# A change to a kernel

A Trainium2 kernel in Tile for eight cores. Each change is traced through the code before it is run; then its result is given, and at the end why.

## The kernel

This version passes the check below. Lines that stand in the diff are not repeated here, as marked.

~~~python
import concourse.bass as bass
from concourse import mybir
BF = mybir.dt.bfloat16
F32 = mybir.dt.float32
ACTF = mybir.ActivationFunctionType
OP = mybir.AluOpType
# ... lines 7 to 16 stand in the diff
        self.ins, self.out = ins, outs[0]
    def run(self):
# ... lines 19 to 264 stand in the diff
~~~

## The check

Each version is built for the chip and then run in the instruction-level simulator with its race detector on. The run must end, and the outputs must be finite and agree with the reference within bounds. A version can fail by a data race, a semaphore race, a deadlock, NaN or inf, wrong values, a read of memory that it has not written, or a refusal by the build. The simulator fills memory that was never written with NaN and refuses most reads of bytes that still belong to an earlier tile. Tile gives a tile its slot at its first write; tiles of one tag take their slots in the order in which the code first writes them, while other ready work may be reordered; a deadlock over slots is found when the kernel is built.

## Change 1, to the kernel above

~~~diff
--- before.py
+++ after.py
@@ -7,10 +7,103 @@
 AX = mybir.AxisListType
 GROUPS = [list(range(8))]
 SHARD = ("core_a", "core_b", "hbm")
-T = 512
-NT = 4
+EPS = 1e-5
 def input_shard_spec():
     return {"L0_attn_x": (SHARD, None, None)}
+class Bank:
+    def __init__(self, idx):
+        self.idx, self.free_at = idx, 0.0
+class PT:
+    def __init__(self, cls, shape, dtype, nm):
+        self.cls, self.shape, self.dtype, self.nm = cls, shape, dtype, nm
+        self.left, self.bank, self.t, self.end = 0, None, None, 0.0
+    def __getitem__(self, k):
+        return self.t[k]
+class Op:
+    def __init__(self, alts, due, deps, alloc, uses, nm):
+        self.alts, self.due, self.alloc, self.uses, self.nm = alts, due, alloc, uses, nm
+        self.deps = [d for d in deps if d is not None]
+        self.start = self.end = self.eng = None
+        self.nleft, self.succ = 0, []
+class Sched:
+    LAT = {"PE": 0.2, "ACT": 0.152, "DVE": 0.15, "POOL": 0.1}
+    SAME = {"PE": 0.0, "ACT": 0.1, "DVE": 0.127, "POOL": 0.1}
+    def __init__(self, classes):
+        self.ops = []
+        self.classes = {c: [Bank(i) for i in idx] for c, idx in classes.items()}
+    def op(self, eng, dur, due, fn, deps=(), alloc=None, uses=(), nm="", alt=None):
+        alts = {eng: (dur, fn, 0.0)}
+        if alt:
+            alts[alt[0]] = alt[1:]
+        uses = list(uses) + ([alloc] if alloc else [])
+        o = Op(alts, due, deps, alloc, uses, nm)
+        for p in uses:
+            p.left += 1
+        self.ops.append(o)
+        return o
+    def run(self, make):
+        ops = self.ops
+        for i, o in enumerate(ops):
+            o.i = i
+            o.deps = [d for d in o.deps if d is not None]
+            o.nleft = len(o.deps)
+            for d in o.deps:
+                d.succ.append(o)
+        free = {e: 0.0 for e in self.LAT}
+        cand = {o.i: o for o in ops if o.nleft == 0}
+        order = []
+        while cand:
+            best = None
+            for e in free:
+                opts = []
+                for o in cand.values():
+                    if e not in o.alts:
+                        continue
+                    dur, fn, pen = o.alts[e]
+                    r = pen
+                    for d in o.deps:
+                        r = max(r, d.end + pen + (self.SAME[e] if d.eng == e else self.LAT[d.eng]))
+                    bank = None
+                    if o.alloc is not None:
+                        fs = [b for b in self.classes[o.alloc.cls] if b.free_at is not None]
+                        if not fs:
+                            continue
+                        bank = min(fs, key=lambda b: b.free_at)
+                        r = max(r, bank.free_at)
+                    opts.append((r, o, bank, dur))
+                if not opts:
+                    continue
+                t = max(free[e], min(x[0] for x in opts))
+                r, o, bank, dur = min((x for x in opts if x[0] <= t + 1e-9), key=lambda x: (x[1].due, x[1].i))
+                if best is None or (t, o.due) < (best[0], best[2].due):
+                    best = (t, e, o, bank, dur)
+            assert best is not None, "stuck"
+            t, e, o, bank, dur = best
+            o.start, o.end, o.eng = t, t + dur, e
+            free[e] = o.end
+            if o.alloc is not None:
+                o.alloc.bank = bank
+                bank.free_at = None
+            for p in o.uses:
+                p.left -= 1
+                p.end = max(p.end, o.end + self.LAT[e])
+                if p.left == 0:
+                    p.bank.free_at = p.end
+            del cand[o.i]
+            order.append(o)
+            for s in o.succ:
+                s.nleft -= 1
+                if s.nleft == 0:
+                    cand[s.i] = s
+        assert len(order) == len(ops)
+        order.sort(key=lambda o: o.start)
+        self.order = order
+        for o in order:
+            if o.alloc is not None:
+                o.alloc.t = make(o.alloc)
+            fn = o.alts[o.eng][1]
+            if fn is not None:
+                fn()
 class Kernel:
     def __init__(self, tc, ins, outs):
         self.tc, self.nc = tc, tc.nc
@@ -19,246 +112,424 @@
         tc = self.tc
         with (
             tc.sbuf_pool(name="const", bufs=1) as self.const,
-            tc.sbuf_pool(name="work", bufs=2) as self.work,
-            tc.sbuf_pool(name="hid", bufs=4) as self.hid,
-            tc.sbuf_pool(name="sc", bufs=6) as self.scp,
-            tc.psum_pool(name="pg", bufs=2) as self.pg,
-            tc.psum_pool(name="pu", bufs=2) as self.pu,
-            tc.psum_pool(name="pacc", bufs=1) as self.pacc,
-            tc.psum_pool(name="pa", bufs=3) as self.pa,
+            tc.sbuf_pool(name="work", bufs=1) as self.work,
+            tc.psum_pool(name="ps", bufs=1) as self.ps,
         ):
-            self.body()
-    def body(self):
-        self.load()
-        self.constants()
-        xn1 = [None, None]
-        x1 = [None, None]
-        x2 = [None, None]
-        xn1[0] = self.layernorm(self.x[0], "A")
-        self.attn_weights()
-        acc = self.ffn(xn1[0])
-        xn1[1] = self.layernorm(self.x[1], "B")
-        x1[0] = self.residual(acc, self.x[0])
-        x2[0], xn3 = self.attention(0, x1[0])
-        acc = self.ffn(xn1[1])
-        x1[1] = self.residual(acc, self.x[1])
-        x2[1], xn3b = self.attention(1, x1[1])
-        acc = self.ffn(xn3)
-        self.finish(0, acc, x2[0])
-        acc = self.ffn(xn3b)
-        self.finish(1, acc, x2[1])
+            self.load()
+            with tc.manual_schedule():
+                self.body()
     def load(self):
-        nc, ins = self.nc, self.ins
-        x = ins["L0_attn_x"]
-        self.x = []
-        for h in range(2):
-            t = self.const.tile([128, NT, 128], BF, name=f"x{h}")
-            self.x.append(t)
-        src = x.rearrange("b (h c p) e -> (b h) p c e", h=2, c=NT, p=128)
-        nc.sync.dma_start(out=self.x[0][:], in_=src[0])
+        nc, ins, const = self.nc, self.ins, self.const
+        x = ins["L0_attn_x"].rearrange("b (c p i) e -> p (b c) i e", c=4, i=2)
+        self.x = const.tile([128, 4, 2, 128], BF, name="x")
         wg, wu, wd = ins["L0_ffn_Wg"], ins["L0_ffn_Wu"], ins["L0_ffn_Wd"]
-        self.wg = self.const.tile([128, 8, 512], BF, name="wg")
-        self.wu = self.const.tile([128, 8, 512], BF, name="wu")
-        self.wd = self.const.tile([128, 8, 4, 128], BF, name="wd")
-        self.wa = self.const.tile([128, 4, 128], BF, name="wa")
-        self.bo = self.const.tile([128, 128], F32, name="bo")
-        self.bo_b = self.const.tile([128, 128], BF, name="bo_b")
+        self.wg = const.tile([128, 8, 512], BF, name="wg")
+        self.wu = const.tile([128, 8, 512], BF, name="wu")
+        self.wd = const.tile([128, 8, 4, 128], BF, name="wd")
+        self.wa = const.tile([128, 4, 128], BF, name="wa")
+        self.bo = const.tile([128, 128], BF, name="bo")
+        nc.sync.dma_start(out=self.x[:, 0:1], in_=x[:, 0:1])
         for k, (a, b) in enumerate([(0, 1), (1, 2), (2, 4), (4, 8)]):
-            nc.scalar.dma_start(out=self.wg[:, a:b], in_=wg[a:b].rearrange("e h f -> h e f"))
+            e1 = nc.scalar if k == 0 else nc.sync
+            e1.dma_start(out=self.wg[:, a:b], in_=wg[a:b].rearrange("e h f -> h e f"))
             nc.sync.dma_start(out=self.wu[:, a:b], in_=wu[a:b].rearrange("e h f -> h e f"))
-            nc.gpsimd.dma_start(out=self.wd[:, a:b], in_=wd[a:b].rearrange("e (c f) h -> f e c h", f=128))
-            if k == 0:
-                nc.sync.dma_start(out=self.x[1][:], in_=src[1])
-                for i, nm in enumerate(["Wq", "Wk", "Wv", "Wo"]):
-                    nc.gpsimd.dma_start(out=self.wa[:, i], in_=ins["L0_attn_" + nm][:, :])
-                nc.gpsimd.dma_start(out=self.bo_b[:], in_=ins["L0_attn_bo"][:].partition_broadcast(128))
+            nc.sync.dma_start(out=self.wd[:, a:b], in_=wd[a:b].rearrange("e (f k) h -> f e k h", k=4))
+            if k == 1:
+                nc.sync.dma_start(out=self.x[:, 1:2], in_=x[:, 1:2])
+        nc.sync.dma_start(out=self.x[:, 2:4], in_=x[:, 2:4])
+        for i, nm in enumerate(["Wq", "Wk", "Wv", "Wo"]):
+            nc.sync.dma_start(out=self.wa[:, i], in_=ins["L0_attn_" + nm][:, :])
+        nc.sync.dma_start(out=self.bo[:], in_=ins["L0_attn_bo"][:].partition_broadcast(128))
     def constants(self):
         nc, const = self.nc, self.const
+        warm = const.tile([128, 512], BF, name="warm")
+        nc.vector.memset(warm[:], 0.0)
         ident = const.tile([128, 128], F32, name="ident")
         nc.vector.memset(ident[:], 1.0)
         nc.gpsimd.affine_select(out=ident[:], in_=ident[:], compare_op=OP.is_equal, fill=0.0,
                                 base=0, pattern=[[-1, 128]], channel_multiplier=1)
+        self.neghalf = const.tile([128, 4], F32, name="neghalf")
+        nc.vector.memset(self.neghalf[:], -0.5)
+        tl = const.tile([128, 4], BF, name="tl")
+        nc.scalar.activation(tl[:], self.neghalf[:], ACTF.Silu)
         self.identb = const.tile([128, 128], BF, name="identb")
         nc.vector.tensor_copy(self.identb[:], ident[:])
-        self.neghalf = const.tile([128, NT], F32, name="neghalf")
-        nc.vector.memset(self.neghalf[:], -0.5)
+        wp = self.ps.tile([128, 512], F32, tag="wp", name="wp", offset=7 * 2048)
+        for _ in range(10):
+            nc.tensor.matmul(wp[:], lhsT=warm[:, 0:128], rhs=warm[:], start=True, stop=True)
         self.qmask = const.tile([128, 4], F32, name="qmask")
-        nc.vector.tensor_reduce(out=self.qmask[:], in_=ident[:].rearrange("p (j h d) -> p h j d", j=4, h=4),
-                                axis=AX.XY, op=OP.add)
+        self.kmask = const.tile([128, 4], F32, name="kmask")
+        self.bdm = const.tile([128, 144], F32, name="bdm")
+        self.tri = const.tile([128, 4, 128], BF, name="tri")
+        self.vaug = [const.tile([128, 2, 16, 9], BF, name=f"vaug{q}") for q in range(4)]
         bd = const.tile([128, 16], F32, name="bd")
-        nc.vector.tensor_reduce(out=bd[:], in_=ident[:].rearrange("p (h d) -> p h d", d=8), axis=AX.X, op=OP.add)
-        self.bdm = const.tile([128, 16, 9], F32, name="bdm")
-        nc.vector.tensor_copy(self.bdm[:], bd[:].unsqueeze(2).broadcast_to([128, 16, 9]))
-        self.vaug = []
-        for h in range(2):
-            v = const.tile([128, NT, 16, 9], BF, name=f"vaug{h}")
-            nc.gpsimd.memset(v[:], 1.0)
-            self.vaug.append(v)
-        self.S = None
+        def masks():
+            nc.vector.tensor_reduce(out=self.qmask[:], in_=ident[:].rearrange("p (j h d) -> p h j d", j=4, h=4),
+                                    axis=AX.XY, op=OP.add)
+            nc.vector.tensor_reduce(out=self.kmask[:], in_=ident[:].rearrange("p (j r) -> p j r", j=4),
+                                    axis=AX.X, op=OP.add)
+        def blocks():
+            nc.vector.tensor_reduce(out=bd[:], in_=ident[:].rearrange("p (h d) -> p h d", d=8), axis=AX.X, op=OP.add)
+            nc.vector.tensor_copy(self.bdm[:].rearrange("p (h n) -> p h n", n=9),
+                                  bd[:].unsqueeze(2).broadcast_to([128, 16, 9]))
+        def pool():
+            nc.gpsimd.memset(self.tri[:], 1.0)
+            nc.gpsimd.affine_select(out=self.tri[:], in_=self.tri[:], compare_op=OP.is_ge, fill=0.0, base=0,
+                                    pattern=[[0, 4], [1, 128]], channel_multiplier=-1)
+            for v in self.vaug:
+                nc.gpsimd.memset(v[:], 1.0)
+        S = self.S
+        S.op("DVE", 0.41, 10.0, masks, nm="masks")
+        S.op("DVE", 0.35, 12.0, blocks, nm="blocks")
+        S.op("POOL", 2.2, 8.0, pool, nm="poolconst")
+    def layernorm(self, x, dst, due, deps, nm, natural=False, fast=False):
+        nc, work, S = self.nc, self.work, self.S
+        st = work.tile([128, 2, 6], F32, name="st" + nm)
+        mv = work.tile([128, 2, 2], F32, name="mv" + nm)
+        rs = work.tile([128, 2], F32, name="rs" + nm)
+        xn = work.tile([128, 2, 128], BF, name="xn" + nm)
+        ps = PT("a", [128, 2, 128], BF, "lnps")
+        def stats():
+            for i in range(2):
+                nc.vector.bn_stats(out=st[:, i], in_=x[:, i])
+            for i in range(2):
+                nc.vector.bn_aggr(out=mv[:, i], in_=st[:, i])
+        def rstd():
+            nc.gpsimd.tensor_scalar_add(rs[:], mv[:, :, 1], EPS)
+            nc.gpsimd.tensor_tensor(out=rs[:], in0=rs[:], in1=self.neghalf[:, 0:2], op=OP.pow)
+        def norm(eng):
+            def go():
+                for i in range(2):
+                    eng.tensor_scalar(out=xn[:, i], in0=x[:, i], scalar1=mv[:, i, 0:1], scalar2=rs[:, i:i + 1],
+                                      op0=OP.subtract, op1=OP.mult)
+            return go
+        def tr():
+            for i in range(2):
+                nc.tensor.transpose(ps[:, i], xn[:, i], self.identb[:])
+        def evac():
+            if natural:
+                nc.scalar.copy(dst.rearrange("e (p i) -> e i p", i=2), ps[:])
+            elif fast:
+                nc.vector.tensor_copy(dst, ps[:].rearrange("e i p -> e (i p)"))
+            else:
+                nc.scalar.copy(dst, ps[:].rearrange("e i p -> e (i p)"))
+        a = S.op("DVE", 0.72, due, stats, deps, nm="stats" + nm)
+        b = S.op("POOL", 0.95, due, rstd, [a], nm="rstd" + nm)
+        c = S.op("DVE", 0.5, due, norm(nc.vector), [b], nm="xn" + nm,
+                 alt=None if fast else ("POOL", 0.55, norm(nc.gpsimd), 0.3))
+        d = S.op("PE", 0.14, due, tr, [c], alloc=ps, nm="tr" + nm)
+        return S.op("DVE" if fast else "ACT", 0.264, due, evac, [d], uses=[ps], nm="xnT" + nm)
+    STEP = 0.92
+    LAG = 6
+    HB = 20
+    SB = 7
+    def T(self, s):
+        return s * self.STEP
+    def ffn_blocks(self, blocks):
+        nc, S, work = self.nc, self.S, self.work
+        self.h = {}
+        self.sl = {}
+        mults, downs = [], []
+        n = 0
+        for b, (T, rhs, rdeps, done) in enumerate(blocks):
+            m = 512 // T
+            nt = T // 128
+            steps = 32 // m
+            acc = PT("acc", [128, nt, 128], F32, "acc")
+            first_due, last_due = self.T(n), self.T(n + steps)
+            dlist = []
+            for s in range(steps):
+                g = PT("f", [128, m, T], F32, "g")
+                u = PT("f", [128, m, T], F32, "u")
+                due = self.T(n)
+                def mm(w, p, s=s, m=m, rhs=rhs):
+                    for t in range(m):
+                        j = s * m + t
+                        lhsT = w[:, j // 4].rearrange("p (f k) -> p k f", k=4)[:, j % 4]
+                        nc.tensor.matmul(p[:, t], lhsT=lhsT, rhs=rhs, start=True, stop=True)
+                def silu(n=n, g=g, m=m, T=T):
+                    self.sl[n] = work.tile([128, m, T], BF, tag=f"s{n % self.SB}", name="s")
+                    nc.scalar.activation(self.sl[n][:], g[:], ACTF.Silu)
+                def mult(n=n, u=u, m=m, T=T):
+                    self.h[n] = work.tile([128, m, T], BF, tag=f"h{n % self.HB}", name="h")
+                    nc.vector.tensor_tensor(out=self.h[n][:], in0=u[:], in1=self.sl[n][:], op=OP.mult)
+                def down(n=n, s=s, m=m, nt=nt, acc=acc):
+                    for t in range(m):
+                        j = s * m + t
+                        for c in range(nt):
+                            nc.tensor.matmul(acc[:, c], lhsT=self.h[n][:, t, c * 128:(c + 1) * 128],
+                                             rhs=self.wd[:, j // 4, j % 4], start=(j == 0 and c == 0),
+                                             stop=(j == 31), skip_group_check=True)
+                rd = list(rdeps)
+                og = S.op("PE", 0.263, due, lambda mm=mm, g=g: mm(self.wg, g), rd, alloc=g, nm=f"G{n}")
+                ou = S.op("PE", 0.263, due, lambda mm=mm, u=u: mm(self.wu, u), rd, alloc=u, nm=f"U{n}")
+                os = S.op("ACT", 0.478, due, silu, [og, mults[n - self.SB] if n >= self.SB else None], uses=[g],
+                          nm=f"silu{n}")
+                om = S.op("DVE", 0.602, due, mult, [ou, os, downs[n - self.HB] if n >= self.HB else None], uses=[u],
+                          nm=f"mult{n}")
+                dd = min(self.T(n + self.LAG), last_due + 2 * self.STEP)
+                od = S.op("PE", 0.264, dd, down, [om, dlist[-1] if dlist else None], alloc=acc if s == 0 else None,
+                          uses=[] if s == 0 else [acc], nm=f"D{n}")
+                mults.append(om)
+                downs.append(od)
+                dlist.append(od)
+                n += 1
+            done(acc, od)
     def attn_weights(self):
-        nc = self.nc
-        ps = self.pa.tile([128, 4, 128], BF, tag="a", name="wT_ps")
+        nc, S = self.nc, self.S
+        ps = PT("a", [128, 4, 128], BF, "wtps")
+        self.waT = self.const.tile([128, 4, 128], BF, name="waT")
+        def tr():
+            for i in range(4):
+                nc.tensor.transpose(ps[:, i], self.wa[:, i], self.identb[:])
+        a = S.op("PE", 0.27, self.T(10), tr, [self.t_start], alloc=ps, nm="wT")
+        return S.op("ACT", 0.478, self.T(10), lambda: nc.scalar.copy(self.waT[:], ps[:]), [a], uses=[ps], nm="waT")
+    def attn_in(self, q, acc, last, due):
+        nc, work, S = self.nc, self.work, self.S
+        x1 = work.tile([128, 2, 128], F32, name=f"x1_{q}")
+        x1b = work.tile([128, 2, 128], F32, name=f"x1b_{q}")
+        xnT = work.tile([128, 256], BF, name=f"xnT2_{q}")
+        a = S.op("DVE", 0.335, due, lambda: nc.vector.scalar_tensor_tensor(
+            out=x1[:], in0=acc[:], scalar=0.5, in1=self.x[:, q], op0=OP.mult, op1=OP.add),
+            [last], uses=[acc], nm=f"x1_{q}")
+        ln = self.layernorm(x1[:], xnT[:], due, [a], f"2_{q}", natural=True)
+        b = S.op("POOL", 0.56, due + 12.0, lambda: nc.gpsimd.tensor_tensor(
+            out=x1b[:], in0=x1[:], in1=self.bo[:].unsqueeze(1).broadcast_to([128, 2, 128]), op=OP.add),
+            [a], nm=f"x1b_{q}")
+        return x1b, b, xnT, ln
+    def attn_exp(self, qs, ctx, due, wdep):
+        nc, work, S = self.nc, self.work, self.S
+        e, ps, deps = {}, {}, []
+        for q in qs:
+            x1b, b, xnT, ln = ctx[q]
+            kq = PT("a", [128, 2, 256], F32, f"kq")
+            def proj(kq=kq, xnT=xnT):
+                for i, w in ((0, 1), (1, 0)):
+                    nc.tensor.matmul(kq[:, i], lhsT=self.waT[:, w], rhs=xnT[:], start=True, stop=True)
+            deps.append(S.op("PE", 0.263, due, proj, [ln, wdep], alloc=kq, nm=f"kq{q}"))
+            e[q] = work.tile([128, 2, 256], BF, name=f"e{q}")
+            ps[q] = kq
+        def ex():
+            for q in qs:
+                nc.scalar.activation(e[q][:], ps[q][:], ACTF.Exp)
+        o = S.op("ACT", 0.956 + 2 * 1.283, due, ex, deps, uses=list(ps.values()), nm=f"exp{qs}")
+        res = {}
+        for q in qs:
+            m = work.tile([128, 2, 256], BF, name=f"m{q}")
+            phi = work.tile([128, 2, 256], BF, name=f"phi{q}")
+            def f(q=q, m=m, phi=phi):
+                nc.vector.tensor_scalar_min(m[:], e[q][:], 1.0)
+                nc.vector.scalar_tensor_tensor(out=phi[:], in0=ps[q][:], scalar=0.0, in1=m[:], op0=OP.max, op1=OP.add)
+            res[q] = (phi, S.op("DVE", 0.93, due + 0.5, f, [o], uses=[ps[q]], nm=f"phi{q}"))
+        return res
+    def attn_core(self, q, ctx, phi, ophi, state, due0, due1, x2, xnT3):
+        nc, work, S = self.nc, self.work, self.S
+        x1b, ob, xnT, ln = ctx[q]
+        D = lambda f: due0 + (due1 - due0) * f
+        vaug = self.vaug[q]
+        vp = PT("a", [128, 2, 128], F32, "vp")
+        def vproj():
+            for c in range(2):
+                nc.tensor.matmul(vp[:, c], lhsT=xnT[:, c * 128:(c + 1) * 128], rhs=self.waT[:, 2],
+                                 start=(c == 0), stop=True, skip_group_check=True)
+        ov = S.op("PE", 0.132, D(0), vproj, [ln, self.o_waT], alloc=vp, nm=f"v{q}")
+        ova = S.op("ACT", 0.3, D(0), lambda: nc.scalar.copy(
+            vaug[:].rearrange("p c h n -> p (c h) n")[:, :, 0:8], vp[:].rearrange("p c (h d) -> p (c h) d", d=8)),
+            [ov], uses=[vp], nm=f"va{q}")
+        kx = work.tile([128, 4, 256], BF, name=f"kx{q}")
+        qx = work.tile([128, 4, 256], BF, name=f"qx{q}")
+        okx, oqx = [], []
         for i in range(4):
-            nc.tensor.transpose(ps[:, i], self.wa[:, i], self.identb[:])
-        self.waT = self.const.tile([128, 4, 128], BF, name="waT")
-        nc.vector.tensor_copy(self.waT[:], ps[:])
-    def layernorm(self, x, nm):
-        nc, work = self.nc, self.work
-        st = work.tile([128, NT, 6], F32, tag="st", name="st")
-        mv = work.tile([128, NT, 2], F32, tag="mv", name="mv")
-        for c in range(NT):
-            nc.vector.bn_stats(out=st[:, c], in_=x[:, c])
-            nc.vector.bn_aggr(out=mv[:, c], in_=st[:, c])
-        rs = work.tile([128, NT], F32, tag="rs", name="rs")
-        nc.gpsimd.tensor_scalar_add(rs[:], mv[:, :, 1], 1e-5)
-        nc.gpsimd.tensor_tensor(out=rs[:], in0=rs[:], in1=self.neghalf[:], op=OP.pow)
-        xn = work.tile([128, NT, 128], BF, tag="xn", name="xn")
-        ps = self.pa.tile([128, NT, 128], BF, tag="a", name="xnT_ps")
-        for c in range(NT):
-            nc.vector.tensor_scalar(out=xn[:, c], in0=x[:, c], scalar1=mv[:, c, 0:1], scalar2=rs[:, c:c + 1],
-                                    op0=OP.subtract, op1=OP.mult)
-            nc.tensor.transpose(ps[:, c], xn[:, c], self.identb[:])
-        xnT = work.tile([128, T], BF, tag="xnT", name="xnT", bufs=4)
-        nc.scalar.copy(xnT[:], ps[:].rearrange("p c e -> p (c e)"))
-        return xnT
-    def ffn(self, xnT):
-        nc = self.nc
-        acc = self.pacc.tile([128, NT, 128], F32, tag="acc", name="acc")
-        for j in range(32):
-            e, k = j // 4, j % 4
-            g = self.pg.tile([128, T], F32, tag="g", name="g")
-            u = self.pu.tile([128, T], F32, tag="u", name="u")
-            nc.tensor.matmul(g[:], lhsT=self.wg[:, e, k * 128:(k + 1) * 128], rhs=xnT[:], start=True, stop=True)
-            nc.tensor.matmul(u[:], lhsT=self.wu[:, e, k * 128:(k + 1) * 128], rhs=xnT[:], start=True, stop=True)
-            s = self.hid.tile([128, T], BF, tag="s", name="s")
-            nc.scalar.activation(s[:], g[:], ACTF.Silu)
-            h = self.hid.tile([128, T], BF, tag="h", name="h")
-            nc.vector.tensor_tensor(out=h[:], in0=u[:], in1=s[:], op=OP.mult)
-            for c in range(NT):
-                nc.tensor.matmul(acc[:, c], lhsT=h[:, c * 128:(c + 1) * 128], rhs=self.wd[:, e, k],
-                                 start=(j == 0 and c == 0), stop=(j == 31), skip_group_check=True)
-        return acc
-    def residual(self, acc, x):
-        x1 = self.work.tile([128, NT, 128], F32, tag="x1", name="x1")
-        self.nc.vector.scalar_tensor_tensor(out=x1[:], in0=acc[:], scalar=0.5, in1=x[:], op0=OP.mult, op1=OP.add)
-        return x1
-    def phi(self, ps, nm):
-        nc, work = self.nc, self.work
-        e = work.tile([128, T], BF, tag="e" + nm, name="e" + nm)
-        nc.scalar.activation(e[:], ps[:], ACTF.Exp)
-        m = work.tile([128, T], BF, tag="m" + nm, name="m" + nm)
-        nc.vector.tensor_scalar_min(m[:], e[:], 1.0)
-        p = work.tile([128, T], BF, tag="phi" + nm, name="phi" + nm)
-        nc.vector.scalar_tensor_tensor(out=p[:], in0=ps[:], scalar=0.0, in1=m[:], op0=OP.max, op1=OP.add)
-        return p
-    def attention(self, hf, x1):
-        nc, work, pa = self.nc, self.work, self.pa
-        xnT = self.layernorm(x1, "a")
-        x1b = work.tile([128, NT, 128], F32, tag="x1b", name="x1b")
-        nc.gpsimd.tensor_tensor(out=x1b[:], in0=x1[:], in1=self.bo_b[:].unsqueeze(1).broadcast_to([128, NT, 128]),
-                                op=OP.add)
-        qp = pa.tile([128, T], F32, tag="a", name="qp")
-        nc.tensor.matmul(qp[:], lhsT=self.waT[:, 0], rhs=xnT[:], start=True, stop=True)
-        kp = pa.tile([128, T], F32, tag="a", name="kp")
-        nc.tensor.matmul(kp[:], lhsT=self.waT[:, 1], rhs=xnT[:], start=True, stop=True)
-        vp = pa.tile([128, NT, 128], F32, tag="a", name="vp")
-        for c in range(NT):
-            nc.tensor.matmul(vp[:, c], lhsT=xnT[:, c * 128:(c + 1) * 128], rhs=self.waT[:, 2],
-                             start=(c == 0), stop=True, skip_group_check=True)
-        vaug = self.vaug[hf]
-        phik = self.phi(kp, "k")
-        phiq = self.phi(qp, "q")
-        nc.scalar.copy(vaug[:].rearrange("p c h n -> p (c h) n")[:, :, 0:8],
-                       vp[:].rearrange("p c (h d) -> p (c h) d", d=8))
-        ktp = pa.tile([128, NT, 128], BF, tag="a", name="ktp")
-        for c in range(NT):
-            nc.tensor.transpose(ktp[:, c], phik[:, c * 128:(c + 1) * 128], self.identb[:])
-        kt = work.tile([128, NT, 128], BF, tag="kt", name="kt")
-        nc.scalar.copy(kt[:], ktp[:])
-        qx = work.tile([128, 4, T], BF, tag="qx", name="qx")
-        for i in range(4):
-            nc.gpsimd.tensor_scalar(out=qx[:, i], in0=phiq[:], scalar1=self.qmask[:, i:i + 1], scalar2=1.0,
-                                    op0=OP.mult, op1=OP.mult)
-        yT = work.tile([128, T], BF, tag="yT", name="yT")
-        for pr in range(NT // 2):
-            kv = pa.tile([128, 2, 16, 9], F32, tag="a", name="kv")
-            for i in range(2):
-                c = pr * 2 + i
-                nc.tensor.matmul(kv[:, i].rearrange("p h n -> p (h n)"), lhsT=kt[:, c],
-                                 rhs=vaug[:, c].rearrange("p h n -> p (h n)"),
-                                 start=(i == 0), stop=True, skip_group_check=True)
-            kvm = work.tile([128, 2, 16, 9], F32, tag="kvm", name="kvm")
-            nc.vector.tensor_tensor(
-                out=kvm[:].rearrange("p i h n -> p i (h n)"), in0=kv[:].rearrange("p i h n -> p i (h n)"),
-                in1=self.bdm[:].rearrange("p h n -> p (h n)").unsqueeze(1).broadcast_to([128, 2, 144]), op=OP.mult)
-            sbf = [None, None]
-            for i in range(2):
-                if self.S is not None:
-                    sb = work.tile([128, 144], BF, tag="sbf", name="sbf", bufs=4)
-                    nc.gpsimd.tensor_copy(sb[:], self.S[:])
-                    sbf[i] = sb
-                Sn = work.tile([128, 144], F32, tag="S", name="S", bufs=4)
-                kvi = kvm[:, i].rearrange("p h n -> p (h n)")
-                if self.S is None:
-                    nc.gpsimd.tensor_copy(Sn[:], kvi)
-                else:
-                    nc.gpsimd.tensor_tensor(out=Sn[:], in0=self.S[:], in1=kvi, op=OP.add)
-                self.S = Sn
-            A = []
-            for i in range(2):
-                c = pr * 2 + i
-                Ac = self.scp.tile([128, 4, 4, 128], BF, tag="A", name="A", bufs=3)
-                for j in range(4):
-                    sp = pa.tile([128, 4, 128], F32, tag="a", name="sp")
-                    nc.tensor.matmul(sp[:], lhsT=phik[32 * j:32 * j + 32, c * 128:(c + 1) * 128],
-                                     rhs=qx[32 * j:32 * j + 32, :, c * 128:(c + 1) * 128], start=True, stop=True)
-                    nc.scalar.copy(Ac[:, j], sp[:])
-                    nc.gpsimd.affine_select(out=Ac[:, j], in_=Ac[:, j], compare_op=OP.is_ge, fill=0.0, base=0,
-                                            pattern=[[0, 4], [1, 128]], channel_multiplier=-1)
-                A.append(Ac)
-            num = pa.tile([128, 2, 16, 9], F32, tag="a", name="num")
-            first = True
-            for i in range(2):
-                c = pr * 2 + i
-                if sbf[i] is not None:
-                    nc.tensor.matmul(num[:, i].rearrange("p h n -> p (h n)"), lhsT=phiq[:, c * 128:(c + 1) * 128],
-                                     rhs=sbf[i][:], start=first, stop=False, skip_group_check=True)
+            for dst, src, mask, lst in ((qx, 1, self.qmask, oqx), (kx, 0, self.kmask, okx)):
+                def spread(eng, dst=dst, src=src, mask=mask, i=i):
+                    return lambda: eng.tensor_scalar(out=dst[:, i], in0=phi[:, src], scalar1=mask[:, i:i + 1],
+                                                     scalar2=1.0, op0=OP.mult, op1=OP.mult)
+                lst.append(S.op("POOL", 0.36, D(0) + (0.3 * i if lst is okx else 0), spread(nc.gpsimd), [ophi],
+                                nm=f"x{q}{i}", alt=("DVE", 0.16, spread(nc.vector), 0.1)))
+        ktp = PT("a", [128, 2, 128], BF, "ktp")
+        kt = work.tile([128, 2, 128], BF, name=f"kt{q}")
+        def trk():
+            for c in range(2):
+                nc.tensor.transpose(ktp[:, c], phi[:, 0, c * 128:(c + 1) * 128], self.identb[:])
+        o1 = S.op("PE", 0.14, D(0.1), trk, [ophi], alloc=ktp, nm=f"ktp{q}")
+        o2 = S.op("ACT", 0.264, D(0.15), lambda: nc.scalar.copy(kt[:], ktp[:]), [o1], uses=[ktp], nm=f"kt{q}")
+        kv = PT("a", [128, 2, 144], F32, "kv")
+        km = work.tile([128, 2, 144], F32, name=f"km{q}")
+        def kvmm():
+            for c in range(2):
+                nc.tensor.matmul(kv[:, c], lhsT=kt[:, c], rhs=vaug[:, c].rearrange("p h n -> p (h n)"),
+                                 start=(c == 0), stop=True, skip_group_check=True)
+        o3 = S.op("PE", 0.16, D(0.2), kvmm, [o2, ova], alloc=kv, nm=f"kv{q}")
+        o4 = S.op("DVE", 0.369, D(0.25), lambda: nc.vector.tensor_tensor(
+            out=km[:], in0=kv[:], in1=self.bdm[:].unsqueeze(1).broadcast_to([128, 2, 144]), op=OP.mult),
+            [o3], uses=[kv], nm=f"km{q}")
+        sbf, osb = [], []
+        for c in range(2):
+            if state["S"] is None:
+                state["S"], state["op"] = km[:, c], o4
+                sbf.append(None)
+                osb.append(None)
+                continue
+            sb = work.tile([128, 144], BF, name=f"sb{q}{c}")
+            Sn = work.tile([128, 144], F32, name=f"S{q}{c}")
+            def cvt(sb=sb, S0=state["S"]):
+                nc.gpsimd.tensor_copy(sb[:], S0)
+            def add(Sn=Sn, S0=state["S"], k=km[:, c]):
+                nc.gpsimd.tensor_tensor(out=Sn[:], in0=S0, in1=k, op=OP.add)
+            osb.append(S.op("POOL", 0.243, D(0.3), cvt, [state["op"]], nm=f"sb{q}{c}"))
+            sbf.append(sb)
+            if not (q == 3 and c == 1):
+                state["op"] = S.op("POOL", 0.443, D(0.3), add, [state["op"], o4], nm=f"S{q}{c}")
+                state["S"] = Sn[:]
+        A, oA = [], []
+        for c in range(2):
+            At = work.tile([128, 4, 4, 128], BF, name=f"A{q}{c}")
+            A.append(At)
+            oc = []
+            for j in range(4):
+                sp = PT("a", [128, 4, 128], F32, "sp")
+                dj = D(0.1 + 0.65 * (c * 4 + j) / 8)
+                o = S.op("PE", 0.263, dj, lambda sp=sp, c=c, j=j: nc.tensor.matmul(
+                    sp[:], lhsT=kx[:, j, c * 128:(c + 1) * 128], rhs=qx[:, :, c * 128:(c + 1) * 128],
+                    start=True, stop=True), oqx + [okx[j]], alloc=sp, nm=f"sc{q}{c}{j}")
+                flag = {}
+                def ev_act(sp=sp, At=At, j=j):
+                    nc.scalar.copy(At[:, j], sp[:])
+                def ev_dve(sp=sp, At=At, j=j, flag=flag):
+                    flag["dve"] = True
+                    nc.vector.tensor_tensor(out=At[:, j], in0=sp[:], in1=self.tri[:], op=OP.mult)
+                def msk(At=At, j=j, flag=flag):
+                    if not flag:
+                        nc.gpsimd.affine_select(out=At[:, j], in_=At[:, j], compare_op=OP.is_ge, fill=0.0, base=0,
+                                                pattern=[[0, 4], [1, 128]], channel_multiplier=-1)
+                o = S.op("ACT", 0.478, dj, ev_act, [o], uses=[sp], nm=f"ev{q}{c}{j}")
+                oc.append(S.op("POOL", 0.579, dj, msk, [o], nm=f"mk{q}{c}{j}"))
+            oA.append(oc)
+        num = PT("a", [128, 2, 16, 9], F32, "num")
+        onum = []
+        for c in range(2):
+            def av(c=c):
+                first = c == 0
+                if sbf[c] is not None:
+                    nc.tensor.matmul(num[:, c].rearrange("p h n -> p (h n)"),
+                                     lhsT=phi[:, 1, c * 128:(c + 1) * 128], rhs=sbf[c][:], start=first, stop=False,
+                                     skip_group_check=True)
                     first = False
                 for h in range(16):
-                    nc.tensor.matmul(num[:, i, h], lhsT=A[i][:, h // 4, h % 4], rhs=vaug[:, c, h],
+                    nc.tensor.matmul(num[:, c, h], lhsT=A[c][:, h // 4, h % 4], rhs=vaug[:, c, h],
                                      start=first, stop=True, skip_group_check=True)
                     first = False
-            den = work.tile([128, 32], F32, tag="den", name="den")
-            numf = num[:].rearrange("p i h n -> p (i h) n")
-            nc.vector.tensor_scalar_add(den[:].unsqueeze(2), numf[:, :, 8:9], 1e-5)
+            deps = oA[c] + [osb[c], ova] + (oA[1] if c == 0 else [onum[0]])
+            onum.append(S.op("PE", 0.48, D(0.8), av, deps, alloc=num if c == 0 else None,
+                             uses=[] if c == 0 else [num], nm=f"av{q}{c}"))
+        y = work.tile([128, 2, 128], BF, name=f"y{q}")
+        den = work.tile([128, 32], F32, name=f"den{q}")
+        def div():
+            nf = num[:].rearrange("p i h n -> p (i h) n")
+            nc.vector.tensor_scalar_add(den[:].unsqueeze(2), nf[:, :, 8:9], EPS)
             nc.vector.reciprocal(den[:], den[:])
-            y = work.tile([128, 2, 128], BF, tag="y", name="y")
-            nc.vector.tensor_tensor(out=y[:].rearrange("p i (h d) -> p (i h) d", d=8), in0=numf[:, :, 0:8],
+            nc.vector.tensor_tensor(out=y[:].rearrange("p i (h d) -> p (i h) d", d=8), in0=nf[:, :, 0:8],
                                     in1=den[:].unsqueeze(2).broadcast_to([128, 32, 8]), op=OP.mult)
-            yp = pa.tile([128, 2, 128], BF, tag="a", name="yp")
-            for i in range(2):
-                nc.tensor.transpose(yp[:, i], y[:, i], self.identb[:])
-            nc.scalar.copy(yT[:, pr * 256:(pr + 1) * 256], yp[:].rearrange("p i t -> p (i t)"))
-        op = pa.tile([128, NT, 128], F32, tag="a", name="op")
-        for c in range(NT):
-            nc.tensor.matmul(op[:, c], lhsT=yT[:, c * 128:(c + 1) * 128], rhs=self.waT[:, 3],
-                             start=(c == 0), stop=True, skip_group_check=True)
-        x2 = work.tile([128, NT, 128], F32, tag="x2", name="x2")
-        nc.vector.tensor_tensor(out=x2[:], in0=op[:], in1=x1b[:], op=OP.add)
-        return x2, self.layernorm(x2, "f")
-    def finish(self, hf, acc, x2):
+        oy = S.op("DVE", 0.95, D(0.85), div, onum, uses=[num], nm=f"y{q}")
+        yp = PT("a", [128, 2, 128], BF, "yp")
+        yT = work.tile([128, 256], BF, name=f"yT{q}")
+        def try_():
+            for k in range(2):
+                nc.tensor.transpose(yp[:, k], y[:, k], self.identb[:])
+        o = S.op("PE", 0.14, D(0.9), try_, [oy], alloc=yp, nm=f"yp{q}")
+        o = S.op("ACT", 0.264, D(0.9), lambda: nc.scalar.copy(yT[:], yp[:].rearrange("p i t -> p (i t)")), [o],
+                 uses=[yp], nm=f"yT{q}")
+        op = PT("a", [128, 2, 128], F32, "op")
+        def oproj():
+            yv = yT[:].rearrange("e (p k) -> e k p", k=2)
+            for k in range(2):
+                nc.tensor.matmul(op[:, k], lhsT=yv[:, k], rhs=self.waT[:, 3], start=(k == 0), stop=True,
+                                 skip_group_check=True)
+        o = S.op("PE", 0.14, D(0.95), oproj, [o], alloc=op, nm=f"op{q}")
+        o = S.op("DVE", 0.335, D(0.95), lambda: nc.vector.tensor_tensor(
+            out=x2, in0=op[:], in1=x1b[:], op=OP.add), [o, ob], uses=[op], nm=f"x2_{q}")
+        return self.layernorm(x2, xnT3, D(1), [o], f"3_{q}")
+    def finish(self, o, nm, dma):
+        tc = self.tc
+        n = o.free_size()
+        every = self.const.tile([128, 8, n], BF, name="every" + nm)
+        def go():
+            with tc.collective(replica_groups=GROUPS, shared_outs=[every[:]], sems=1) as cc:
+                (recv,) = cc.sems
+                inc = cc.remote_dma_broadcast_einops(every[:], o[:], remote_sem=recv, repeat="R p f -> S p R f")
+                cc.wait_inc(recv, inc, acquire=[every[:]])
+            dma(every)
+        return go
+    def body(self):
         nc, tc = self.nc, self.tc
-        o = self.work.tile([128, NT, 128], BF, tag="o", name="o")
-        nc.vector.scalar_tensor_tensor(out=o[:], in0=acc[:], scalar=0.5, in1=x2[:], op0=OP.mult, op1=OP.add)
-        every = self.const.tile([128, 8, NT * 128], BF, name=f"every{hf}")
-        with tc.collective(replica_groups=GROUPS, shared_outs=[every[:]], sems=1) as cc:
-            (recv,) = cc.sems
-            inc = cc.remote_dma_broadcast_einops(every[:], o[:].rearrange("p c e -> p (c e)"), remote_sem=recv,
-                                                 repeat="R p f -> S p R f")
-            cc.wait_inc(recv, inc, acquire=[every[:]])
-        dst = self.out.rearrange("r (h c p) e -> h r p c e", h=2, c=NT, p=128)
-        for r in range(8):
-            eng = nc.sync if r % 2 == 0 else nc.scalar
-            eng.dma_start(out=dst[hf, r], in_=every[:, r].rearrange("p (c e) -> p c e", c=NT))
+        const, work = self.const, self.work
+        S = self.S = Sched({"f": [0, 1, 2, 3], "acc": [4], "a": [5, 6, 7]})
+        self.constants()
+        xnT1 = [const.tile([128, 256], BF, name=f"xnT1_{q}") for q in range(4)]
+        xnT3 = [const.tile([128, 256], BF, name=f"xnT3_{q}") for q in range(4)]
+        x2 = [const.tile([128, 2, 128], F32, name=f"x2_{q}") for q in range(4)]
+        l1 = []
+        for q in range(4):
+            l1.append(self.layernorm(self.x[:, q], xnT1[q][:], -10.0 if q == 0 else self.T(16 * q - 10),
+                                     [] if q == 0 else [self.t_start], f"1_{q}", fast=q == 0))
+            if q == 0:
+                self.t_start = l1[0]
+        self.o_waT = self.attn_weights()
+        ctx, phis, l3, state = {}, {}, {}, {"S": None, "op": None}
+        T = self.T
+        win = {0: (35, 54), 1: (45, 72), 2: (69, 88), 3: (79, 104)}
+        oa = work.tile([128, 512], BF, name="oa")
+        fin_dep = []
+        ov = self.out.rearrange("r (c p i) e -> c p r i e", c=4, i=2)
+        def dma_a(every):
+            for a in range(2):
+                nc.sync.dma_start(out=ov[a].rearrange("p r i e -> p r (i e)"), in_=every[:, :, a * 256:(a + 1) * 256])
+        def residual(acc, last, o, x2v, nm):
+            n = x2v.free_size()
+            return S.op("DVE", 0.07 + n / 960, T(0), lambda: nc.vector.scalar_tensor_tensor(
+                out=o, in0=acc[:].rearrange("p c e -> p (c e)"), scalar=0.5, in1=x2v, op0=OP.mult, op1=OP.add),
+                [last], uses=[acc], nm="fin" + nm)
+        def done1(q):
+            def go(acc, last):
+                ctx[q] = self.attn_in(q, acc, last, T(16 * q + 17))
+                if q % 2:
+                    phis.update(self.attn_exp([q - 1, q], ctx, T(16 * q + 20), self.o_waT))
+                    for k in (q - 1, q):
+                        l3[k] = self.attn_core(k, ctx, *phis[k], state, T(win[k][0]), T(win[k][1]), x2[k][:],
+                                               xnT3[k][:])
+            return go
+        def done3(q):
+            def go(acc, last):
+                x2v = x2[q][:].rearrange("p i e -> p (i e)")
+                fin_dep.append(residual(acc, last, oa[:, q * 256:(q + 1) * 256] if q < 2 else ob[:], x2v, f"f{q}"))
+                if q == 1:
+                    S.op("POOL", 4.0, T(112), self.finish(oa, "a", dma_a), fin_dep[:2] + [l3[3]], nm="colA")
+                elif q == 2:
+                    S.op("POOL", 4.0, T(113), self.finish(ob, "b", lambda every: nc.sync.dma_start(
+                        out=ov[2].rearrange("p r i e -> p r (i e)"), in_=every[:])), fin_dep[2:], nm="colB")
+            return go
+        def done4(i):
+            def go(acc, last):
+                o = work.tile([128, 128], BF, name=f"oc{i}")
+                r = residual(acc, last, o[:], x2[3][:, i], f"g{i}")
+                S.op("POOL", 4.0, T(200 + i), self.finish(o, f"c{i}", lambda every: nc.sync.dma_start(
+                    out=ov[3, :, :, i], in_=every[:])), [r], nm=f"colC{i}")
+            return go
+        ob = work.tile([128, 256], BF, name="ob")
+        class Later:
+            pass
+        blocks = [(256, xnT1[q][:], [l1[q]], done1(q)) for q in range(4)]
+        l3deps = [[], [], [], []]
+        blocks += [(256, xnT3[q][:], l3deps[q], done3(q)) for q in range(3)]
+        blocks += [(128, xnT3[3][:, i * 128:(i + 1) * 128], l3deps[3], done4(i)) for i in range(2)]
+        orig = blocks[3][3]
+        def done_last(acc, last):
+            orig(acc, last)
+            for q in range(4):
+                l3deps[q].append(l3[q])
+        blocks[3] = blocks[3][:3] + (done_last,)
+        self.ffn_blocks(blocks)
+        S.run(lambda p: self.ps.tile(p.shape, p.dtype, tag=f"{p.nm}_{p.bank.idx}", name=p.nm,
+                                     offset=p.bank.idx * 2048))
 def kernel(tc, ins, outs):
     Kernel(tc, ins, outs).run()
~~~

### Trace

1. Hunks in order.
   - Top: `T`, `NT` go, `EPS` comes. `Bank`, `PT`, `Op` and `Sched` form a build-time list scheduler that chooses engine, emission order and PSUM bank.
   - `run`: pools become `const`, `work`, `ps`, all with bufs=1. The body runs under `tc.manual_schedule()`.
   - `load`: one `x` tile [128,4,2,128], `wd` split `(f k)`, almost all DMAs on sync.
   - `constants`: warm-up matmuls in bank 7, `kmask`, `tri`, four `vaug`, and three scheduled constant ops.
   - `layernorm`, `ffn_blocks`, attention, `finish`, `body`: work by quarters of 256 tokens, tags `s0..s6` and `h0..h19`, banks f=0-3, acc=4, a=5-7, and four collectives.

2. Token layout. Input token is c*256+2p+i, held at `x[p, c, i]`. `evac` for FFN writes `(i p)` columns, so `acc[:, c]` holds tokens 2p+c and `x1` adds `self.x[:, q]` in the same layout. Attention needs causal order: `dst.rearrange("e (p i) -> e i p", i=2)` places a token at column 2p+i, which is its natural index. On return, `yT[:].rearrange("e (p k) -> e k p", k=2)` picks tokens 2p+k for `op[:, k]`, matching `x1b[p, k]`. Output view `(c p i)` agrees, and `ov[3, :, :, i]` is p r e against `every` [128,8,128].

3. Hidden layout. `wg` column f*4+k is taken by `"p (f k) -> p k f"`, and `wd` uses `"e (f k) h -> f e k h"`. Both sides give hidden index 4f+k for j%4=k. The sum over hidden units is consistent.

4. FFN PSUM. With T=256, m=2 and 16 steps; g is 2*256*4=2048 B, one bank. Two `start=True` matmuls share it at disjoint columns. Does the second destroy the first? The Trainium skill's PSUM page says `first_mm` clears bits and not data, and each product here is complete in one matmul, so no. The acc starts at `j == 0 and c == 0`; c=1 at j=0 finds clear bits and overwrites, and later steps add. The last step, s=15, has j=30,31. For T=128, m=4, 8 steps, nt=1, j ends at 31. The chain `dlist[-1]` keeps downs after the starting one.

5. Ring tags. At n=7 `silu` reuses `s0`; its dependency is `mults[0]`, the reader. At n=20 `mult` reuses `h0` after `downs[0]`. The emission sort is by start, and every dependency begins at or after its predecessor's end with positive durations, so the earlier tile's last use is emitted before the new tile.

6. Bank reuse. `bank.free_at` becomes None at allocation and returns as `p.end` only when `left == 0`; the next allocation has `r >= free_at`. So `make` is called after all uses of the former tile are emitted. How the builder treats many tags at one `offset` is not in the printed lines. No two simultaneously used PTs share a bank, so the source gives it an orderable sequence. `wp` in bank 7 is finished before the scheduled ops are emitted.

7. Can the list scheduler get stuck? Class a has three banks. Holders `lnps`, `vp`, `ktp`, `kv`, `sp`, `yp`, `op` free themselves with one further op. `num` needs `av1` and division, and `av1` can still wait through `osb[1]` for `kv`, which takes another bank. `kq0` waits for `kq1`, so a pair can hold one bank while awaiting another. Two other banks still turn over. Class f: G and U have equal dues and are ready together, so pairs are taken in n order. A later block running ahead could block an earlier one through `mults[n - self.SB]`, but that needs a later block's layernorm before an earlier one's, for example `l3[1]` before `l3[0]`; the state chain and dues (windows 35-54, 45-72) favour the other order. No stuck state is found.

8. Constants without declared dependencies: is `qmask` read before it is written? At t=0 DVE takes `stats1_0` (due -10); at 0.72 `masks` is ready at r=0 while `xn` still waits on POOL. It starts then. `poolconst` is ready at 0 and POOL has no other ready op, so it goes first. `blocks` has due 12 and no dependency, far before `km0`. All are emitted before their readers, and Tile sees real accesses.

9. Attention algebra. `proj` puts K at index 0 and Q at 1. `kx[:, j]` keeps features with p//32=j, `qx[:, h]` those with (p//8)%4=h, so their 128-row product is head 4j+h, indexed `A[c][:, h // 4, h % 4]`. The mask keeps q-k>=0. `tri` is only consumed in the unused `ev_dve`.

10. State. q=0,c=0: no prior state, S=km[:,0]. c=1: `sb` copies that, then S adds km[:,1]. A middle trip, q=1,c=0, copies the sum of two chunks. q=3,c=1 copies and skips the unused add. Each `sb` excludes its own chunk. `S0=state["S"]` is bound at definition, so there is no late binding.

11. `num`. In q=0,c=0 the h=0 matmul starts; other heads overwrite clear bits. In c=1, `first` is False, `sbf[1]` overwrites 144 clear columns and the heads add. For q>=1 the state matmul starts. `onum[0]` orders c=1. None entries in `deps` are filtered in `Op`.

12. Operands. POOL touches only SBUF (`rs`, `xn`, `x1b`, `kx`, `S`, `A`). `mult`, `phi`, `km`, `x1`, `x2` each take one PSUM tensor, respecting the one-PSUM-input limit on VectorE. Narrow outputs go to SBUF; bf16 PSUM tiles are written only by even-length, unit-step transposes.

13. DMA casts. `wd`, `wa`, `bo` move from gpsimd to sync, and the Trainium skill allows a cast only on the GpSimd queue. `x`, `wg`, `wu` went through sync or scalar into BF tiles already, so those inputs are bf16. The drawn dtype of the other three is not printed; being of the same model, bf16 is likely. This stays a small risk.

14. Space. const is about 42 KiB plus `every` 8+4+2+2=16 KiB; rings 27 KiB; per quarter about 23 KiB, 92 in all. The total of roughly 180 KiB is clear of 208.

15. Late lists and collectives. `done_last` fills `l3deps` before block 4 executes `list(rdeps)`. Block 8's colC ops follow residuals on `oc0`, `oc1`. Each collective has its own `every`, source and `sems=1`; the output DMAs come after `wait_inc` with `acquire`. All cores emit the same POOL order: colA at due 112 waits for `l3[3]`, so blocking POOL cannot starve attention. Names in const and work are distinct apart from the ring tiles `s` and `h`, for example `xn1_0`, `xn2_0`, `xn3_0`.

16. Weighing. No wrong index, unwritten read or cycle was found. The riskiest new access is reuse of one PSUM bank under different tags, closed in the source by `r = max(r, bank.free_at)`. Remaining doubt lies in builder handling of `offset` and in input dtypes. The forecast is a pass.

Verdict before the run: it passes the check (chance of passing: 82 in 100).

### Result

The version passed the check.

## Why change 1 passed

A near version read memory that it had not written, or went out of bounds:

~~~text
concourse.bass_interp.WorkerFailure: Worker process crashed during simulation: 1 (exit code 1), 2 (exit code 1), 3 (exit code 1), 4 (exit code 1), 5 (exit code 1), 6 (exit code 1), 7 (exit code 1), 8 (exit code 1)
Worker 1 raised RuntimeError: Attempt to read data for sbuf tensor xnT1_0_162 (id: 26) accessed memory that's uninitialized
(The other workers' errors are in this exception's `raised`, and on stderr.)
~~~

From that version to this one:

~~~diff
--- before.py
+++ after.py
@@ -46,4 +46,5 @@
         for i, o in enumerate(ops):
             o.i = i
+            o.deps = [d for d in o.deps if d is not None]
             o.nleft = len(o.deps)
             for d in o.deps:
@@ -260,5 +261,5 @@
                                              rhs=self.wd[:, j // 4, j % 4], start=(j == 0 and c == 0),
                                              stop=(j == 31), skip_group_check=True)
-                rd = rdeps if s == 0 else []
+                rd = list(rdeps)
                 og = S.op("PE", 0.263, due, lambda mm=mm, g=g: mm(self.wg, g), rd, alloc=g, nm=f"G{n}")
                 ou = S.op("PE", 0.263, due, lambda mm=mm, u=u: mm(self.wu, u), rd, alloc=u, nm=f"U{n}")
@@ -292,5 +293,5 @@
             out=x1[:], in0=acc[:], scalar=0.5, in1=self.x[:, q], op0=OP.mult, op1=OP.add),
             [last], uses=[acc], nm=f"x1_{q}")
-        ln = self.layernorm(x1, xnT[:], due, [a], f"2_{q}", natural=True)
+        ln = self.layernorm(x1[:], xnT[:], due, [a], f"2_{q}", natural=True)
         b = S.op("POOL", 0.56, due + 12.0, lambda: nc.gpsimd.tensor_tensor(
             out=x1b[:], in0=x1[:], in1=self.bo[:].unsqueeze(1).broadcast_to([128, 2, 128]), op=OP.add),
~~~

The break was emission order. Under `tc.manual_schedule()` the instructions are emitted by `fn()` in scheduler order, so a reader scheduled before its writer reads unwritten bytes. The code decides this rule: an op becomes a candidate only when `nleft` is zero, and `nleft` counts only the listed deps.

The near version had `rd = rdeps if s == 0 else []`. From the second step of a block on, G and U had no dependency on the layernorm. Their only limits were a free engine and a free bank; the due time only ranks ops that are already ready. At time 0 the tensor engine would find steps 1 and up of block 0 ready while G0 waited for `l1[0]`, so matmuls reading `xnT1_0` would be emitted before `evac` wrote it. The message names exactly that tensor: "sbuf tensor xnT1_0_162 ... uninitialized". It names no instruction, but only G and U of block 0 read `xnT1_0`, and G0 and U0 kept their dependency, so the reading matmul is one of the later steps.

This version's `rd = list(rdeps)` gives every step the dependency. Because `list(rdeps)` is evaluated while `ffn_blocks` runs, `done_last` has already filled `l3deps` before block 4.

The other two edits do not write or order `xnT1_0`: the None filter in `run` repeats the one in `Op`, and `x1[:]` alters only the second layernorm's operand.

On a chip. No chip run of this version is shown, and a pass in the simulator leaves that open.

The trace in hindsight. The outcome was right, but the deciding line was never tested: no step examines `rd = list(rdeps)` for G and U of later steps. Step 15 quotes `list(rdeps)` only for when the lists are filled.

Step 8 is right, though its "All are emitted before their readers" was asserted without the readers' times: `masks` starts at 0.72, long before the first phi.

Step 15 is wrong in "blocking POOL" if that means `cc.wait_inc`: by default `cc.wait_inc` only declares that the semaphore will gain a count and holds no engine, and this core's later accesses of `every` wait for it. Attention could not be starved by `cc.wait_inc` itself. The same step gives both colC ops to block 8, but `done4(0)` belongs to block 7.

Step 7's "No stuck state is found" was partly a guess from dues; the pass settles that the schedule completed. Steps 6 and 13 rested on unprinted builder handling and input dtypes; the pass settles both for the check.

To carry over. When a kernel emits instructions from its own dependency-driven scheduler, check that every op that reads a buffer, in every loop trip and not only the first, lists that buffer's writer among its deps, directly or through another op's deps, unless the writer is certain to be emitted earlier.
